# A change to a kernel

A Trainium2 kernel in raw Bass. Each change is traced through the code before it is run; then its result is given, and at the end why.

## The inputs

The reference program's inputs, by name, type and shape:

~~~text
x: float32 [16, 128, 128]
cond_256: float32 [16, 32]
fside_BxS_0: float32 [16, 128]
L0_cond_norm_w: float32 [128, 32]
L0_cond_up_w: float32 [1024, 128]
L0_cond_down_w: float32 [128, 512]
L1_cond_W_t1: float32 [128, 32]
L1_cond_b_t1: float32 [128]
L1_cond_W_t2: float32 [128, 128]
L1_cond_b_t2: float32 [128]
L1_cond_W_c: float32 [768, 128]
L1_cond_b_c: float32 [768]
L1_cond_W_qkv: float32 [384, 128]
L1_cond_b_qkv: float32 [384]
L1_cond_W_o: float32 [128, 128]
L1_cond_b_o: float32 [128]
L1_cond_W_f1: float32 [512, 128]
L1_cond_b_f1: float32 [512]
L1_cond_W_f2: float32 [128, 512]
L1_cond_b_f2: float32 [128]
L2_cond_weight: float32 [128]
L2_cond_bias: float32 [128]
L2_cond_lin_w: float32 [128, 32]
L2_cond_lin_b: float32 [128]
L3_cond_Wd: float32 [128, 128]
L3_cond_bd: float32 [128]
L3_cond_Wu: float32 [128, 128]
L3_cond_bu: float32 [128]
L3_cond_Wdd: float32 [16384, 32]
L3_cond_bdd: float32 [16384]
L3_cond_Wdu: float32 [16384, 32]
L3_cond_bdu: float32 [16384]
~~~

## The kernel

This version passes the check below. Parts that the changes do not touch are left out, as marked.

~~~python
from contextlib import ExitStack
import concourse.bass as bass
from concourse import mybir
ALU = mybir.AluOpType
ACT = mybir.ActivationFunctionType
F32 = mybir.dt.float32
BF16 = mybir.dt.bfloat16
F16 = mybir.dt.float16
AX_X = mybir.AxisListType.X
B = 16
P = 128
D = 128
FF = 512
NF = FF // D
CD = 32
NH = 16
DH = D // NH
# ... lines 18 to 23 stand in the diff
NPROD = 6
NROW = NPROD * DH
NROWM = NROW + 3
HB = NH // 2
# ... lines 28 to 32 left out
ROUND32 = 12582912.0
SM_SCALE = float(DH) ** -0.5
# ... lines 35 to 42 stand in the diff
def build_program(nc, t_in, out):
    ctx = ExitStack()
    with ctx:
# ... lines 46 to 50 left out
        s_banks = ctx.enter_context(nc.psum_tensor("s_banks", [P, 2, 512], F32))
        st_banks = ctx.enter_context(nc.psum_tensor("st_banks", [P, 2, 512], F32))
        bank7 = ctx.enter_context(nc.psum_tensor("bank7", [P, 512], F32))
        bk = [bank[0][:, :], bank[1][:, :], bank[2][:, :], s_banks[:, 0, :], s_banks[:, 1, :],
              st_banks[:, 0, :], st_banks[:, 1, :], bank7[:, :]]
        bk16 = [b.bitcast(F16) for b in bk]
        bkb = [b.bitcast(BF16) for b in bk]
        ident = sb("ident", [P, P])
# ... lines 59 to 63 left out
        wt = sb("wt", [P, NW])
# ... lines 65 to 70 left out
        condT = sb("condT", [P, B])
# ... lines 72 to 76 left out
        z1 = sb("z1", [P, 3, B])
        z2 = sb("z2", [P, 3, B])
        tanb = sb("tanb", [P, B])
        cvec = sb("cvec", [P, 6, B])
        boa1 = sb("boa1", [P, B])
        bfa2 = sb("bfa2", [P, B])
# ... lines 83 to 86 left out
        wdd_nat = sb("wdd_nat", [P, D * CD])
        wdu_nat = sb("wdu_nat", [P, D * CD])
        wdd_t = sb("wdd_t", [P, D * CD])
        wdu_t = wdd_nat
        hl_blocks = sb("hl_blocks", [P, 4, B])
# ... lines 92 to 97 left out
        x2 = sb("x2", [P, B, D])
# ... lines 99 to 115 left out
        xn = sb("xn", [P, D])
# ... lines 117 to 132 left out
        h2T = sb("h2T", [P, 2, D])
        g2T = sb("g2T", [P, 2, FF])
        fT = sb("fT", [P, D])
        x3 = sb("x3", [P, 2, D])
# ... lines 137 to 146 left out
        names = """ld_up ld_down ld_w ld_vec ld_cond ld_wdd ld_wdu ld_bias out_written ident_ready const_ready
# ... lines 148 to 152 left out
            hq_ready hqTp_done hqT_ready y_done x1_ready bn1_ready agg_ready var_ready rstd1_ready shift_ready
            xn_ready h1Tp_done h1T_ready qkv_done qk_ready split_part split_ready dup_ready kp_done qp_done kst_ready
            qst_ready s_done max_ready max_part m_ready q2_done q2_ready st_done probs_ready pv_done den_ready o_ready
            op_done oT_ready yp_done yT_ready y2_done x2_ready bn2_ready agg2_ready var2_ready rstd2_ready
            xn2_ready h2Tp_done h2T_ready f1_done g2_ready f2_done fT_ready f3_done x3_ready bn3_ready
            mv3_ready ve3_ready rstd3_ready xn3_ready xn3T_done outT_ready wnow_ready dn_done dT_ready up_done
            fin_ready pool_began stack_ready""".split()
        s = {n: sem(n) for n in names}
        s_x = [sem(f"ld_x{g}") for g in range(B // GROUP)]
# ... lines 162 to 175 stand in the diff
            return min(t + 1, B) if isinstance(t, int) else t + 1
        def col(ap, t):
            return ap[:, t] if isinstance(t, int) else ap[:, bass.ds(t, 1)]
        def tile(ap, t):
            return ap[:, t, :] if isinstance(t, int) else ap[:, bass.ds(t, 1), :].rearrange("p o d -> p (o d)")
        def pcol(ap, t):
            return ap[:, t:t + 1] if isinstance(t, int) else ap[:, bass.ds(t, 1)]
        def vec(r, n=1):
            return wt[:, VEC + r:VEC + r + n]
        block = ctx.enter_context(nc.Block())
        @block.sync
        def _(sp):
# ... lines 188 to 197 left out
            sp.dma_start(nat3(QKV, 3), rows(t_in["L1_cond_W_qkv"])).then_inc(s["ld_w"], 16)
            sp.dma_start(nat[:, WO:WO + D], t_in["L1_cond_W_o"]).then_inc(s["ld_w"], 16)
# ... lines 200 to 226 left out
        def _(pool):
            pool.memset(ident[:, :], 0.0).then_inc(s["const_ready"], 1)
# ... lines 229 to 233 left out
            pool.memset(stack[:, :, :, :, :], 0.0).then_inc(s["stack_ready"], 1)
            pool.memset(hl_blocks[:, :, :], 0.0).then_inc(s["stack_ready"], 1)
            pool.wait_ge(s["stack_ready"], 2)
            pool.memset(stack[:, :, 1, :, NROW:NROWM], 1.0).then_inc(s["stack_ready"], 1)
            pool.memset(vaug[:, :, :, :], 1.0).then_inc(s["stack_ready"], 1)
# ... lines 239 to 242 left out
            def quantise(t, lo):
                if on(t, lo, 2):
                    u = t - 2
                    i = (lo - 2) % 2
                    upto(pool, "hqTp_done", u - 1)
                    pool.wait_ge(s["qs_ready"], u + 1)
                    pool.sem_inc(s["pool_began"], 1)
# ... lines 250 to 275 stand in the diff
                pool.tensor_tensor(rstd[:, c], vtmp[:, 4, c], neghalf[:, c], ALU.pow).then_inc(s["rstd2_ready"], 1)
            def adapter(t, lo):
                if on(t, lo, 5):
                    i = (lo - 5) % 2
                    u = t - 5
                    pool.wait_ge(s["dw_ready"], 8)
# ... lines 282 to 284 left out
                    pool.tensor_tensor(wd_now[:, i, :], tile(wd_b, u), wd_base[:, :], ALU.add).then_inc(s["wnow_ready"], 1)
                    pool.tensor_tensor(wu_now[:, i, :], tile(wu_b, u), wu_base[:, :], ALU.add).then_inc(s["wnow_ready"], 1)
# ... lines 287 to 294 left out
        def _(pe):
            pe.wait_ge(s["ident_ready"], 1)
            def turn(b, c0, n=4, rows=P):
                for j in range(n):
                    mm = pe.transpose(bk[b][:, j * D:j * D + rows], nat[0:rows, c0 + j * D:c0 + (j + 1) * D],
                                      ident[0:rows, 0:rows])
                mm.then_inc(s["natT_done"], 1)
            pe.wait_ge(s["ld_cond"], 16 * 4)
            pe.transpose(bk[3][:, 0:B], cond4[:, :, :].rearrange("b q h -> b (q h)"), ident[0:B, 0:B])
            for j, w in enumerate((wt1_nat, normw_nat, linw_nat)):
                mm = pe.transpose(bk[3][0:CD, (j + 1) * D:(j + 2) * D], w[:, :], ident[:, :])
            mm.then_inc(s["small_done"], 1)
            pe.wait_ge(s["ld_up"], 16)
            turn(0, 0)
            turn(1, 512)
            pe.wait_ge(s["small_ready"], 2)
            for j in (1, 0, 2):
                mm = pe.matmul(bk[4][:, j * B:(j + 1) * B], small[:, j, :], condT[0:CD, :], start=True, stop=True)
            mm.then_inc(s["vec1_done"], 1)
# ... lines 314 to 336 stand in the diff
                    pe.wait_ge(s["hT_ready"], u + 1)
                    if lo - 2 >= 2:
                        pe.wait_ge(s["hid_ready"], u - 1)
                    for j in (1, 0):
                        mm = pe.matmul(bk[(1, 3)[j] + i], hT[:, i, :], wt[:, UP + j * FF:UP + (j + 1) * FF],
                                       start=True, stop=True)
                    mm.then_inc(s["u_done"], 1)
                if on(t, lo, 0):
                    pe.wait_ge(s["h0_ready"], t + 1)
                    upto(pe, "hT_ready", t)
                    pe.transpose(bk[0][:, 0:P], h0[:, lo % 2, :], ident[:, :]).then_inc(s["hTp_done"], 1)
# ... lines 348 to 353 stand in the diff
                                       start=(c == 0), stop=(c == NF - 1))
                    mm.then_inc(s["y_done"], 1)
# ... lines 356 to 390 stand in the diff
                for j in range(8):
                    mm = pe.matmul(bk[DW_BANK[n]][:, j * 64:(j + 1) * 64],
                                   w[:, :].rearrange("p (a l) -> p l a", l=32)[:, 8 * k + j, :], blocks,
                                   start=True, stop=True)
                mm.then_inc(s["dw_done"], 1)
# ... lines 396 to 399 left out
            def values(u, slot, hf):
                pe.wait_ge(s["probs_ready"], 2 * u + hf + 1)
                v = vaug[:, slot, :, :].rearrange("p h w -> p (h w)")
                for j, c, ch in heads(hf):
                    w = slice((2 * ch + j) * VW, (2 * ch + j) * VW + VN)
                    mm = pe.matmul(bk[7][:, w], probs[:, hf, j, c, :], v[:, w], start=True, stop=True)
                mm.then_inc(s["pv_done"], 1)
            def rows_of(j, n):
                return slice(ROW * j, ROW * j + n)
            def stacked(b, i, which, done):
                for c in range(NCH):
                    mm = pe.transpose(bkb[b][:, c * P:(c + 1) * P],
                                      stack[:, i, which, 2 * c:2 * c + 2, :].rearrange("p h r -> p (h r)"), identb[:, :])
                mm.then_inc(s[done], 1)
            def plain_scores(u, i, hf):
                upto(pe, "max_ready", 2 * u + hf)
                for j, c, ch in heads(hf):
                    r = rows_of(j, NROW)
                    mm = pe.matmul(s_banks[:, j, c * P:(c + 1) * P], qst[r, ch, :], kst[r, i, ch, :],
                                   start=True, stop=True)
                mm.then_inc(s["s_done"], 1)
            def turned_scores(u, i, hf):
                upto(pe, "probs_ready", 2 * u + hf)
                for j, c, ch in heads(hf):
                    r = rows_of(j, NROWM)
                    mm = pe.matmul(st_banks[:, j, c * P:(c + 1) * P], kst[r, i, ch, :], qst2[r, ch, :],
                                   start=True, stop=True)
# ... lines 427 to 432 stand in the diff
                    stacked(1, (lo - 2) % 4, 0, "qp_done")
                if on(t, lo, 0):
                    pe.wait_ge(s["xn_ready"], t + 1)
                    if lo >= 4:
                        pe.wait_ge(s["x2_ready"], t - 3)
                    pe.transpose(bk[0][:, 0:P], xn[:, :], ident[:, :]).then_inc(s["h1Tp_done"], 1)
# ... lines 439 to 446 stand in the diff
                    pe.wait_ge(s["m_ready"], b + 1)
                    pe.wait_ge(s["kst_ready"], min(t - 1, B) if isinstance(t, int) else t - 1)
                    stacked(2, (lo - 3) % 4, 0, "q2_done")
                if on(t, lo, 0):
                    pe.wait_ge(s["h1T_ready"], t + 1)
                    if lo == 1:
                        pe.wait_ge(s["qk_ready"], 2)
# ... lines 454 to 481 stand in the diff
                if on(t, lo, 3):
                    if lo == 3:
                        pe.wait_ge(s["dw_ready"], 4)
                    pe.wait_ge(s["q2_ready"], b + 1)
                    turned_scores(b, (lo - 3) % 2, 0)
                if on(t, lo, 4):
                    pe.wait_ge(s["yT_ready"], c + 1)
# ... lines 489 to 511 stand in the diff
                    u, i = t - 6, (lo - 6) % 2
# ... lines 513 to 515 left out
                if on(t, lo, 1):
# ... lines 517 to 520 left out
                    for c in range(NF):
                        mm = pe.matmul(bk[1 + i][:, c * P:(c + 1) * P], wt[:, WF1 + c * D:WF1 + (c + 1) * D], h2T[:, i, :],
                                       start=True, stop=True)
                    mm.then_inc(s["f1_done"], 1)
# ... lines 525 to 536 stand in the diff
                    upto(pe, "outT_ready", u)
                    pe.transpose(bk[5][:, 0:P], xn3[:, i, :], ident[:, :]).then_inc(s["xn3T_done"], 1)
                if on(t, lo, 6):
                    u, i = t - 6, (lo - 6) % 2
                    pe.wait_ge(s["dT_ready"], u + 1)
# ... lines 542 to 548 stand in the diff
            act.dma_start(normw_nat[:, :], t_in["L0_cond_norm_w"]).then_inc(s["ld_cond"], 16)
            act.dma_start(wt1_nat[:, :], t_in["L1_cond_W_t1"]).then_inc(s["ld_cond"], 16)
# ... lines 551 to 564 stand in the diff
                    act.wait_ge(s["rinv_ready"], t // GROUP + 1 if isinstance(t, int) else B // GROUP)
                    if lo >= 2:
                        act.wait_ge(s["hTp_done"], t - 1)
                    act.activation(h0[:, lo % 2, :], tile(x, t), ACT.Copy, scale=pcol(rinv, t)).then_inc(s["h0_ready"], 1)
# ... lines 569 to 572 left out
                if on(t, lo, 0):
                    act.wait_ge(s["hTp_done"], t + 1)
                    act.activation(hT[:, lo % 2, :], bk[0][:, 0:P], ACT.Copy, scale=pcol(scale0, t)).then_inc(s["hT_ready"], 1)
                if on(t, lo, 4):
# ... lines 577 to 595 stand in the diff
                k = n % 4
                act.copy(dst[:, 8 * k:8 * k + 8, :, :], bk[DW_BANK[n]].rearrange("p (l q b) -> p l q b", l=8, q=4)
                         ).then_inc(s["dw_ready"], 1)
            def attend(t, lo):
                b, c = t - 3, t - 4
# ... lines 601 to 606 stand in the diff
                    act.activation(xn[:, :], tile(x1, t), ACT.Identity, bias=pcol(shift, t), scale=pcol(rstd, t)
                                   ).then_inc(s["xn_ready"], 1)
                if on(t, lo, 2):
                    act.wait_ge(s["qp_done"], t - 2 + 1)
                    act.copy(qst[:, :, :].rearrange("p c k -> p (c k)"), bkb[1]).then_inc(s["qst_ready"], 1)
                if on(t, lo, 0):
                    act.wait_ge(s["h1Tp_done"], t + 1)
                    act.activation(h1T[:, :], bk[0][:, 0:P], ACT.Identity, bias=pcol(cvec[:, B1, :], t),
                                   scale=pcol(cvec[:, G1, :], t)).then_inc(s["h1T_ready"], 1)
                def exps(hf):
                    act.wait_ge(s["st_done"], 2 * b + hf + 1)
                    upto(act, "pv_done", 2 * b + hf - 1)
                    act.activation(probs[:, hf].rearrange("p j c q -> p j (c q)"), st_banks[:, :, :], ACT.Exp,
                                   scale=SM_SCALE).then_inc(s["probs_ready"], 1)
                if on(t, lo, 4):
                    act.wait_ge(s["op_done"], c + 1)
                    act.copy(oT[:, :], bk[0][:, 0:P]).then_inc(s["oT_ready"], 1)
                    act.wait_ge(s["yp_done"], c + 1)
                    act.activation(yT[:, :], bk[0][:, 0:P], ACT.Identity, bias=pcol(boa1, c),
                                   scale=pcol(cvec[:, A1, :], c)).then_inc(s["yT_ready"], 1)
                if on(t, lo, 3):
# ... lines 628 to 641 stand in the diff
                    act.wait_ge(s["dn_done"], u + 1)
# ... lines 643 to 649 stand in the diff
                    act.wait_ge(s["xn3T_done"], u + 1)
                    act.activation(outT[:, i, :], bk[5][:, 0:P], ACT.Identity, bias=pcol(c2[:, 1, :], u), scale=w2[:, :]
                                   ).then_inc(s["outT_ready"], 1)
                if on(t, lo, 1):
# ... lines 654 to 657 left out
                    for c in range(NF):
# ... lines 659 to 665 stand in the diff
            def squares(g):
                c = slice(GROUP * g, GROUP * (g + 1))
                dve.wait_ge(s_x[g], 16)
                dve.tensor_tensor(x1[:, c, :], x[:, c, :], x[:, c, :], ALU.mult).then_inc(s["ssq_ready"], 1)
                dve.wait_ge(s["ssq_ready"], 2 * g + 1)
                dve.tensor_reduce(ssq[:, 0, c], x1[:, c, :], AX_X, ALU.add).then_inc(s["ssq_ready"], 1)
                dve.wait_ge(s["ssq_ready"], 2 * g + 2)
                dve.tensor_scalar(ssq[:, 1, c], ssq[:, 0, c], 1.0 / D, 1e-6, ALU.mult, ALU.add).then_inc(s["ms_ready"], 1)
            dve.wait_ge(s["ident_ready"], 1)
            dve.tensor_copy(ident16[:, :], ident[:, :]).then_inc(s["ident16_ready"], 1)
            dve.tensor_copy(identb[:, :], ident[:, :]).then_inc(s["ident16_ready"], 1)
# ... lines 677 to 681 left out
            dve.tensor_copy(condT[:, :], bk[3][:, 0:B]).then_inc(s["small_ready"], 1)
            dve.tensor_copy(small[:, :, :].rearrange("p a d -> p (a d)"), bk[3][0:CD, D:4 * D]).then_inc(s["small_ready"], 1)
            dve.wait_ge(s["natT_done"], 1)
            dve.tensor_copy(wt[:, 0:512], bk[0]).then_inc(s["upT_ready"], 1)
            dve.wait_ge(s["vec1_done"], 1)
            dve.tensor_scalar(scale0[:, :], bk[4][:, B:2 * B], 1.0, None, ALU.add).then_inc(s["scale0_ready"], 1)
            dve.tensor_copy(z1[:, 2, :], bk[4][:, 0:B])
            dve.tensor_copy(z2[:, 1, :], bk[4][:, 2 * B:3 * B]).then_inc(s["z1_ready"], 1)
# ... lines 690 to 696 stand in the diff
            dve.tensor_scalar(down_q[:, :], down_nat[:, :], wmean[:, 2:3], ROUND32, ALU.mult, ALU.add
                              ).then_inc(s["wround_ready"], 1)
            dve.wait_ge(s["wround_ready"], 2)
# ... lines 700 to 718 stand in the diff
                dve.tensor_tensor(vtmp[:, 0, c], me, mo, ALU.add)
                dve.tensor_tensor(vtmp[:, 1, c], me, mo, ALU.subtract)
                dve.tensor_tensor(vtmp[:, 2, c], bnst[:, c, 2], bnst[:, c, 5], ALU.add).then_inc(s[agg], 1)
                dve.wait_ge(s[agg], 2 * n + 1)
                dve.tensor_scalar(negmean[:, c], vtmp[:, 0, c], -0.5, None, ALU.mult)
                dve.tensor_tensor(vtmp[:, 3, c], vtmp[:, 1, c], vtmp[:, 1, c], ALU.mult)
                dve.tensor_scalar(vtmp[:, 5, c], vtmp[:, 2, c], 1.0 / D, 1e-5, ALU.mult, ALU.add).then_inc(s[agg], 1)
                dve.wait_ge(s[agg], 2 * n + 2)
# ... lines 727 to 733 stand in the diff
                    u, i = t - 2, (lo - 2) % 2
# ... lines 735 to 737 left out
                    dve.tensor_tensor(hid[:, i, :], bk[1 + i], gate[:, i, :], ALU.mult).then_inc(s["hid_ready"], 1)
                if on(t, lo, 5):
                    u = t - 5
                    dve.wait_ge(s["y_done"], u + 1)
                    dve.scalar_tensor_tensor(out=tile(x1, u), in0=bk[6][:, 0:D], scalar=pcol(osc, u), in1=tile(x, u),
                                             op0=ALU.mult, op1=ALU.add).then_inc(s["x1_ready"], 1)
                if on(t, lo, 2):
                    u, i = t - 2, (lo - 2) % 2
                    dve.wait_ge(s["hid_ready"], u + 1)
                    dve.tensor_reduce(amax[:, i:i + 1], hid[:, i, :], AX_X, ALU.max, apply_absolute_value=True
                                      ).then_inc(s["amax_ready"], 1)
                if on(t, lo, 5):
                    u = t - 5
                    dve.wait_ge(s["x1_ready"], u + 1)
                    dve.bn_stats(tile(bnst, u), tile(x1, u)).then_inc(s["bn1_ready"], 1)
                if on(t, lo, 2):
                    u, i = t - 2, (lo - 2) % 2
                    dve.wait_ge(s["amax_ready"], u + 1)
                    dve.tensor_scalar(s127[:, i:i + 1], amax[:, i:i + 1], 1e-5, 1.0 / 127.0, ALU.max, ALU.mult
                                      ).then_inc(s["s127_ready"], 1)
                    dve.wait_ge(s["s127_ready"], u + 1)
# ... lines 759 to 769 stand in the diff
                    dve.tensor_scalar(c2[:, 0, :], tanb[:, :], vec(R_L2B), vec(R_L2W), ALU.add, ALU.mult
                                      ).then_inc(s["c2_ready"], 1)
                    dve.wait_ge(s["th1_ready"], 3)
# ... lines 773 to 788 stand in the diff
                                      ).then_inc(s["cvec_ready"], 1)
                    dve.wait_ge(s["vecT_ready"], 2)
                    dve.scalar_tensor_tensor(out=wd_base[:, :], in0=wt[:, BDD:BDD + D], scalar=0.1, in1=wt[:, WD:WD + D],
# ... lines 792 to 808 stand in the diff
                    dve.wait_ge(s["kp_done"], a + 1)
                    dve.tensor_copy(kst[:, (lo - 2) % 2].rearrange("p c k -> p (c k)"), bkb[2]).then_inc(s["kst_ready"], 1)
                if on(t, lo, 4):
                    dve.wait_ge(s["pv_done"], 2 * c + 2)
                    o_v = bk[7][:, 0:NH * VW].rearrange("p (h d) -> p h d", d=VW)
                    dve.reciprocal(rden[:, :], o_v[:, :, DH]).then_inc(s["den_ready"], 1)
                    dve.wait_ge(s["den_ready"], c + 1)
                    dve.tensor_tensor(o_tok[:, :].rearrange("p (h d) -> p h d", d=DH), o_v[:, :, 0:DH],
                                      rden[:, :].unsqueeze(2).broadcast_to([P, NH, DH]), ALU.mult).then_inc(s["o_ready"], 1)
                if on(t, lo, 3):
                    dve.wait_ge(s["q2_done"], b + 1)
                    dve.tensor_copy(qst2[:, :, :].rearrange("p c k -> p (c k)"), bkb[2]).then_inc(s["q2_ready"], 1)
                if on(t, lo, 0):
                    dve.wait_ge(s["qkv_done"], t + 1)
                    dve.tensor_tensor(qk[:, :, :].rearrange("p a d -> p (a d)"), bk[1][:, 0:2 * D], bqkv[:, 0:2 * D],
                                      ALU.add).then_inc(s["qk_ready"], 1)
# ... lines 825 to 836 left out
                    dve.tensor_tensor(tile(x2, c), bk[0][:, 0:D], tile(x1, c), ALU.add).then_inc(s["x2_ready"], 1)
# ... lines 838 to 858 left out
                if on(t, lo, 4):
                    dve.wait_ge(s["x2_ready"], c + 2)
                    dve.bn_stats(tile(bnst, c), tile(x2, c)).then_inc(s["bn2_ready"], 1)
                if on(t, lo, 2):
                    dve.wait_ge(s["max_ready"], 2 * a + 2)
# ... lines 864 to 867 left out
                    dve.wait_ge(s["max_part"], 3 * a + 2)
# ... lines 869 to 885 stand in the diff
                        dve.wait_ge(s["rstd2_ready"], 2)
                    dve.tensor_scalar(xn[:, :], tile(x2, t), pcol(negmean, t), pcol(rstd, t), ALU.add, ALU.mult
                                      ).then_inc(s["xn2_ready"], 1)
                if on(t, lo, 4):
                    u, i = t - 4, (lo - 4) % 2
                    upto(dve, "xn3T_done", u - 1)
                    dve.wait_ge(s["rstd3_ready"], u + 1)
                    dve.tensor_scalar(xn3[:, i, :], x3[:, i, :], mv3[:, i, 0:1], rstd3[:, i:i + 1], ALU.subtract, ALU.mult
                                      ).then_inc(s["xn3_ready"], 1)
# ... lines 895 to 901 stand in the diff
                    dve.wait_ge(s["bn3_ready"], u + 1)
                    dve.bn_aggr(mv3[:, i, :], st3[:, i, :]).then_inc(s["mv3_ready"], 1)
                    dve.wait_ge(s["mv3_ready"], u + 1)
                    dve.tensor_scalar(ve3[:, i:i + 1], mv3[:, i, 1:2], 1e-5, None, ALU.add).then_inc(s["ve3_ready"], 1)
                if on(t, lo, 6):
# ... lines 907 to 913 stand in the diff
        'L1_cond_b_f2', 'L2_cond_weight', 'L2_cond_bias', 'L2_cond_lin_w', 'L2_cond_lin_b', 'L3_cond_Wd',
# ... lines 915 to 930 left out
~~~

## The check

Each version is built for the chip and then run in the instruction-level simulator with its race detector on. The run must end, and the outputs must be finite and agree with the reference within bounds. A version can fail by a data race, a semaphore race, a deadlock, NaN or inf, wrong values, a read of memory that it has not written, or a refusal by the build. The simulator fills memory that was never written with NaN and refuses most reads of bytes that still belong to an earlier tile.

## Change 1, to the kernel above

~~~diff
--- before.py
+++ after.py
@@ -18,6 +18,7 @@
 GROUP = 4
 FAST = (8, 4)
 DEEP = (8, 4)
+AHEAD = 2
 WIDE = (4, 4)
 ROW = 64
 NCH = NH // 2
@@ -35,8 +36,8 @@
 UP, QKV, WO, WF1, WF2 = 0, 1024, 1408, 1536, 2048
 WC, WT2, WD, WU, BDD, BDU, VEC = 2560, 3328, 3456, 3584, 3712, 3840, 3968
 NW = 4096
-DW_BANK = (3, 4, 5, 6, 3, 4, 1, 2)
-STAT_PARTS = (slice(0, 12), slice(12, B))
+DW_BANK = (3, 5, 6, 7, 6, 7, 5, 6)
+STAT_PARTS = (slice(0, B // 2), slice(B // 2, B))
 R_FSIDE, R_BT1, R_BT2, R_BC, R_BO, R_BF1, R_BF2, R_L2W, R_L2B, R_LINB, R_BD, NVEC = (
     0, 16, 17, 18, 24, 25, 29, 30, 31, 32, 33, 34)
 G1, B1, G2, B2, A1, A2 = range(6)
@@ -162,14 +163,18 @@
         def upto(eng, name, n):
             if not isinstance(n, int) or n > 0:
                 eng.wait_ge(s[name], n)
-        def pipeline(eng, step, lag, first, unroll):
-            for t in range(first):
+        def pipeline(eng, step, lag, first, unroll, begun=0, then=None):
+            for t in range(begun, first):
                 step(t, t)
             with eng.Fori(0, (B - first) // unroll) as turn:
                 for i in range(unroll):
                     step(turn * unroll + (first + i), first + i)
             for t in range(B, B + lag):
                 step(t, t)
+                if then and t >= B + AHEAD:
+                    then(t - B - AHEAD, t - B - AHEAD)
+        def at(t, *steps):
+            return isinstance(t, int) and t in steps
         def on(t, lo, lag):
             return lo >= lag and not (isinstance(t, int) and t - lag >= B)
         def counted(t):
@@ -250,26 +255,30 @@
                     pool.tensor_scalar(hq[:, i, :], hid[:, i, :], qs[:, i:i + 1], ROUND16, ALU.mult, ALU.add
                                        ).then_inc(s["hq_ready"], 1)
             pipeline(pool, quantise, 2, *FAST)
-            for n, c in enumerate(STAT_PARTS):
+            def attention_norm(n):
+                c = STAT_PARTS[n]
                 pool.wait_ge(s["var_ready"], n + 1)
                 pool.tensor_tensor(rstd[:, c], vtmp[:, 4, c], neghalf[:, c], ALU.pow).then_inc(s["rstd1_ready"], 1)
                 pool.wait_ge(s["rstd1_ready"], n + 1)
                 pool.tensor_tensor(shift[:, c], negmean[:, c], rstd[:, c], ALU.mult).then_inc(s["shift_ready"], 1)
+            attention_norm(0)
             def duplicate(t, lo):
+                if at(t, 3):
+                    attention_norm(1)
                 if on(t, lo, 0):
                     i = lo % 4
                     pool.wait_ge(s["split_ready"], t + 1)
                     pool.sem_inc(s["pool_began"], 1)
                     q, k = stack32[:, i, 0], stack32[:, i, 1]
                     w = DH // 2
-                    def at(a, n):
+                    def piece(a, n):
                         return a[:, :, n * w:(n + 1) * w]
                     def twice(a, n):
-                        return at(a, n).unsqueeze(2).broadcast_to([P, NH, 2, w])
+                        return piece(a, n).unsqueeze(2).broadcast_to([P, NH, 2, w])
                     pool.tensor_copy(q[:, :, 3 * w:7 * w].rearrange("p h (r c) -> p h r c", r=2)[:, :, :, 0:w], twice(q, 0))
-                    pool.tensor_copy(at(q, 1), at(q, 4))
+                    pool.tensor_copy(piece(q, 1), piece(q, 4))
                     pool.tensor_copy(k[:, :, w:3 * w].rearrange("p h (r c) -> p h r c", r=2), twice(k, 0))
-                    pool.tensor_copy(at(k, 3), at(k, 4)).then_inc(s["dup_ready"], 1)
+                    pool.tensor_copy(piece(k, 3), piece(k, 4)).then_inc(s["dup_ready"], 1)
             pipeline(pool, duplicate, 0, *WIDE)
             for n, c in enumerate(STAT_PARTS):
                 pool.wait_ge(s["var2_ready"], n + 1)
@@ -314,23 +323,14 @@
             pe.wait_ge(s["dsum_ready"], 1)
             pe.wait_ge(s["const_ready"], 3)
             pe.matmul(bk[2][:, 0:1], ones[:, :], wmean[:, 0:1], start=True, stop=True).then_inc(s["dtot_done"], 1)
-            pe.wait_ge(s["ld_w"], 16 * 7)
-            turn(6, 1024)
-            turn(7, 1536)
-            pe.wait_ge(s["small_ready"], 2)
-            turn(3, 2048)
             pe.wait_ge(s["down16_ready"], 1)
             pe.wait_ge(s["ident16_ready"], 2)
             for c in range(NF):
                 mm = pe.transpose(bk16[5][:, c * D:(c + 1) * D], down_t16[:, c * D:(c + 1) * D], ident16[:, :])
             mm.then_inc(s["downT_done"], 1)
+            pe.wait_ge(s["upT_ready"], 2)
             pe.wait_ge(s["wmean_ready"], 1)
-            turn(2, 2560)
             pe.wait_ge(s["z1_ready"], 1)
-            turn(4, 3072)
-            pe.wait_ge(s["upT_ready"], 2)
-            pe.wait_ge(s["downT_ready"], 1)
-            pe.wait_ge(s["wts_ready"], 5)
             def mlp_a(t, lo):
                 if on(t, lo, 2):
                     u, i = t - 2, (lo - 2) % 2
@@ -348,6 +348,9 @@
                 if on(t, lo, 5):
                     u, i = t - 5, (lo - 5) % 2
                     pe.wait_ge(s["hqT_ready"], u + 1)
+                    if lo == 5:
+                        pe.wait_ge(s["downT_ready"], 1)
+                        pe.wait_ge(s["wts_ready"], 4)
                     upto(pe, "x1_ready", u)
                     for c in range(NF):
                         mm = pe.matmul(bk[6][:, 0:D], hqT[:, i, c * D:(c + 1) * D], down_wT[:, c, :],
@@ -356,35 +359,35 @@
                 if on(t, lo, 4):
                     u, i = t - 4, (lo - 4) % 2
                     pe.wait_ge(s["hq_ready"], u + 1)
+                    if lo == 4:
+                        pe.wait_ge(s["downT_ready"], 1)
                     upto(pe, "hqT_ready", u)
                     for c in range(NF):
                         mm = pe.transpose(bk16[5][:, c * D:(c + 1) * D], hq[:, i, c * D:(c + 1) * D], ident16[:, :])
                     mm.then_inc(s["hqTp_done"], 1)
-                if isinstance(t, int) and t == B:
+                if at(t, 0):
+                    pe.wait_ge(s["ld_w"], 16 * 7)
+                if at(t, 0, 1, 2, 3, 4):
+                    upto(pe, "wts_ready", t - 1)
+                    turn((7, 6)[t % 2], 1024 + 512 * t)
+                if at(t, 5):
                     pe.wait_ge(s["ld_vec"], 16 * 14)
+                    pe.wait_ge(s["wts_ready"], 5)
                     turn(7, WC + 1024, 3)
                     pe.transpose(bk[7][:, 3 * D:3 * D + NVEC], nat[0:NVEC, VEC:VEC + D], ident[0:NVEC, 0:NVEC]
                                  ).then_inc(s["natT_done"], 1)
-                if isinstance(t, int) and t == B + 2:
-                    pe.wait_ge(s["hT_ready"], B)
+                if at(t, 7):
+                    pe.wait_ge(s["vecT_ready"], 2)
                     pe.wait_ge(s["s1_ready"], 1)
-                    pe.matmul(bk[0][:, 0:B], wt[:, WT2:WT2 + D], z1[:, 2, :], start=True, stop=True
+                    pe.matmul(bk[7][:, 0:B], wt[:, WT2:WT2 + D], z1[:, 2, :], start=True, stop=True
                               ).then_inc(s["vec2_done"], 1)
-                if isinstance(t, int) and t == B + 3:
-                    pe.wait_ge(s["vecT_ready"], 2)
+                if at(t, B + 1):
+                    pe.wait_ge(s["z2_ready"], 1)
                     pe.wait_ge(s["s2_ready"], 1)
                     for j in range(6):
                         mm = pe.matmul(bk[7][:, j * B:(j + 1) * B], wt[:, WC + j * D:WC + (j + 1) * D], z2[:, 2, :],
                                        start=True, stop=True)
                     mm.then_inc(s["cvec_done"], 1)
-            pipeline(pe, mlp_a, 5, *FAST)
-            pe.wait_ge(s["hid_ready"], B)
-            pe.wait_ge(s["x1_ready"], B)
-            pe.wait_ge(s["hqT_ready"], B)
-            pe.wait_ge(s["z2_ready"], 1)
-            pe.wait_ge(s["cvec_ready"], 1)
-            pe.wait_ge(s["hl_ready"], 1)
-            pe.wait_ge(s["wddt_ready"], 1)
             blocks = hl_blocks[:, :, :].rearrange("p q b -> p (q b)")
             def adapter_weights(n):
                 w, k = (wdd_t, wdu_t)[n // 4], n % 4
@@ -427,6 +430,16 @@
                 mm.then_inc(s["st_done"], 1)
             def attend(t, lo):
                 a, b, c = t - 2, t - 3, t - 4
+                if at(t, 0):
+                    pe.wait_ge(s["hT_ready"], B)
+                    pe.wait_ge(s["hid_ready"], B)
+                if at(t, 1):
+                    pe.wait_ge(s["hl_ready"], 1)
+                    pe.wait_ge(s["wddt_ready"], 1)
+                    pe.wait_ge(s["hqT_ready"], B)
+                if at(t, 2):
+                    pe.wait_ge(s["x1_ready"], B)
+                    pe.wait_ge(s["cvec_ready"], 1)
                 if on(t, lo, 2):
                     pe.wait_ge(s["dup_ready"], a + 1)
                     pe.wait_ge(s["qk_ready"], 2 * min(t, B) if isinstance(t, int) else 2 * t)
@@ -439,8 +452,8 @@
                 if on(t, lo, 2):
                     upto(pe, "q2_ready", min(t - 3, B) if isinstance(t, int) else t - 3)
                     stacked(2, (lo - 2) % 4, 1, "kp_done")
-                if lo < 2:
-                    adapter_weights(2 * lo)
+                if at(t, 1, 2):
+                    adapter_weights(2 * t - 2)
                 if on(t, lo, 4):
                     values(c, lo % 4, 1)
                 if on(t, lo, 3):
@@ -454,28 +467,16 @@
                     upto(pe, "qst_ready", t - 1)
                     pe.matmul(bk[1][:, 0:3 * D], h1T[:, :], wt[:, QKV:QKV + 3 * D], start=True, stop=True
                               ).then_inc(s["qkv_done"], 1)
-                if isinstance(t, int) and t == B + 2:
-                    pe.wait_ge(s["max_ready"], 2 * B)
-                    pe.wait_ge(s["wddt_ready"], 2)
-                    adapter_weights(4)
-                if isinstance(t, int) and t == B + 3:
-                    pe.wait_ge(s["qst_ready"], B)
-                    adapter_weights(6)
                 if on(t, lo, 4):
                     pe.wait_ge(s["o_ready"], c + 1)
                     pe.wait_ge(s["h1T_ready"], counted(t))
                     pe.transpose(bk[0][:, 0:P], o_tok[:, :], ident[:, :]).then_inc(s["op_done"], 1)
                 if on(t, lo, 2):
                     if lo == 2:
-                        pe.wait_ge(s["dw_ready"], 2)
+                        pe.wait_ge(s["dw_ready"], 1)
                     pe.wait_ge(s["kst_ready"], a + 1)
                     pe.wait_ge(s["qst_ready"], a + 1)
                     plain_scores(a, (lo - 2) % 2, 0)
-                if isinstance(t, int) and t == B + 2:
-                    adapter_weights(5)
-                if isinstance(t, int) and t == B + 3:
-                    pe.wait_ge(s["q2_ready"], B)
-                    adapter_weights(7)
                 if on(t, lo, 4):
                     pe.wait_ge(s["oT_ready"], c + 1)
                     pe.matmul(bk[0][:, 0:P], wt[:, WO:WO + D], oT[:, :], start=True, stop=True).then_inc(s["yp_done"], 1)
@@ -489,23 +490,38 @@
                     pe.transpose(bk[0][:, 0:P], yT[:, :], ident[:, :]).then_inc(s["y2_done"], 1)
                 if on(t, lo, 2):
                     plain_scores(a, (lo - 2) % 2, 1)
-                if lo < 2:
-                    adapter_weights(2 * lo + 1)
+                if at(t, 1, 2):
+                    adapter_weights(2 * t - 1)
                 if on(t, lo, 3):
                     turned_scores(b, (lo - 3) % 2, 1)
                     upto(pe, "o_ready", b)
                     values(b, (lo - 3) % 4, 0)
-            pipeline(pe, attend, 4, *WIDE)
-            pe.wait_ge(s["probs_ready"], 2 * B)
-            pe.wait_ge(s["x2_ready"], B + 1)
-            pe.wait_ge(s["dw_ready"], 8)
             def mlp_c(t, lo):
+                if at(t, 0):
+                    pe.wait_ge(s["max_ready"], 2 * B)
+                if at(t, 1):
+                    pe.wait_ge(s["qst_ready"], B)
+                    pe.wait_ge(s["probs_ready"], 2 * B)
+                    pe.wait_ge(s["wddt_ready"], 2)
+                if at(t, 2):
+                    pe.wait_ge(s["q2_ready"], B)
+                    pe.wait_ge(s["o_ready"], B)
+                if at(t, 3):
+                    pe.wait_ge(s["x2_ready"], B + 1)
+                if at(t, 4):
+                    pe.wait_ge(s["dw_ready"], 5)
+                if at(t, 5):
+                    pe.wait_ge(s["dw_ready"], 7)
+                if at(t, 6):
+                    pe.wait_ge(s["dw_ready"], 8)
+                if at(t, 1, 2, 3, 4):
+                    adapter_weights(t + 3)
                 if on(t, lo, 3):
                     u, i = t - 3, (lo - 3) % 2
                     pe.wait_ge(s["g2_ready"], u + 1)
                     upto(pe, "fT_ready", u)
                     for c in range(NF):
-                        mm = pe.matmul(bk[3][:, 0:P], wt[:, WF2 + c * D:WF2 + (c + 1) * D], g2T[:, i, c * P:(c + 1) * P],
+                        mm = pe.matmul(bk[4][:, 0:P], wt[:, WF2 + c * D:WF2 + (c + 1) * D], g2T[:, i, c * P:(c + 1) * P],
                                        start=(c == 0), stop=(c == NF - 1))
                     mm.then_inc(s["f2_done"], 1)
                 if on(t, lo, 6):
@@ -525,12 +541,12 @@
                 if on(t, lo, 0):
                     pe.wait_ge(s["xn2_ready"], t + 1)
                     upto(pe, "h2T_ready", t)
-                    pe.transpose(bk[0][:, 0:P], xn[:, :], ident[:, :]).then_inc(s["h2Tp_done"], 1)
+                    pe.transpose(bk[3][:, 0:P], xn[:, :], ident[:, :]).then_inc(s["h2Tp_done"], 1)
                 if on(t, lo, 3):
                     u = t - 3
                     pe.wait_ge(s["fT_ready"], u + 1)
                     upto(pe, "x3_ready", u)
-                    pe.transpose(bk[4][:, 0:P], fT[:, :], ident[:, :]).then_inc(s["f3_done"], 1)
+                    pe.transpose(bk[0][:, 0:P], fT[:, :], ident[:, :]).then_inc(s["f3_done"], 1)
                 if on(t, lo, 5):
                     u, i = t - 5, (lo - 5) % 2
                     pe.wait_ge(s["xn3_ready"], u + 1)
@@ -542,7 +558,9 @@
                     upto(pe, "fin_ready", u)
                     pe.matmul(bk[7][:, 0:D], dT[:, :], wu_now[:, i, :], start=True, stop=False)
                     pe.matmul(bk[7][:, 0:D], outT[:, i, :], ident[:, :], start=False, stop=True).then_inc(s["up_done"], 1)
-            pipeline(pe, mlp_c, 6, *DEEP)
+            pipeline(pe, mlp_a, 5, *FAST, then=attend)
+            pipeline(pe, attend, 4, *WIDE, begun=5 - AHEAD, then=mlp_c)
+            pipeline(pe, mlp_c, 6, *DEEP, begun=4 - AHEAD)
         @block.scalar
         def _(act):
             act.dma_start(cond4[:, :, :], t_in["cond_256"].unsqueeze(1).broadcast_to([B, 4, CD])).then_inc(s["ld_cond"], 16)
@@ -551,14 +569,8 @@
             act.dma_start(linw_nat[:, :], t_in["L2_cond_lin_w"]).then_inc(s["ld_cond"], 16)
             act.wait_ge(s["natT_done"], 2)
             act.copy(wt[:, 512:1024], bk[1]).then_inc(s["upT_ready"], 1)
-            act.wait_ge(s["natT_done"], 4)
-            act.copy(wt[:, 1536:2048], bk[7]).then_inc(s["wts_ready"], 1)
-            act.wait_ge(s["natT_done"], 5)
-            act.copy(wt[:, 2048:2560], bk[3]).then_inc(s["wts_ready"], 1)
             act.wait_ge(s["downT_done"], 1)
             act.copy(down_wT[:, :, :].rearrange("p c d -> p (c d)"), bk16[5][:, 0:FF]).then_inc(s["downT_ready"], 1)
-            act.wait_ge(s["natT_done"], 6)
-            act.copy(wt[:, 2560:3072], bk[2]).then_inc(s["wts_ready"], 1)
             act.wait_ge(s["scale0_ready"], 1)
             def mlp_a(t, lo):
                 if on(t, lo, 0):
@@ -577,19 +589,21 @@
                     i = (lo - 4) % 2
                     act.wait_ge(s["hqTp_done"], t - 4 + 1)
                     act.activation(hqT[:, i, :], bk16[5][:, 0:FF], ACT.Copy, bias=-ROUND16).then_inc(s["hqT_ready"], 1)
-                if isinstance(t, int) and t == B:
+                if at(t, 0, 1, 2, 3, 4):
+                    act.wait_ge(s["natT_done"], t + 3)
+                    act.copy(wt[:, 1024 + 512 * t:1536 + 512 * t], bk[(7, 6)[t % 2]]).then_inc(s["wts_ready"], 1)
+                if at(t, 5):
                     act.wait_ge(s["natT_done"], 9)
                     act.copy(wt[:, VEC:VEC + NVEC], bk[7][:, 384:384 + NVEC]).then_inc(s["vecT_ready"], 1)
                     act.copy(wt[:, 3584:3968], bk[7][:, 0:384]).then_inc(s["vecT_ready"], 1)
-                if isinstance(t, int) and t == B + 1:
+                if at(t, 6):
                     act.wait_ge(s["z1_ready"], 3)
                     act.wait_ge(s["vecT_ready"], 1)
                     act.activation(z1[:, 1, :], z1[:, 0, :], ACT.Tanh, scale=0.5).then_inc(s["th1_ready"], 1)
                     act.activation(tanb[:, :], z2[:, 1, :], ACT.Tanh, bias=vec(R_LINB)).then_inc(s["th1_ready"], 1)
-                if isinstance(t, int) and t == B + 2:
+                if at(t, B):
                     act.wait_ge(s["z2_ready"], 1)
                     act.activation(z2[:, 1, :], z2[:, 0, :], ACT.Tanh, scale=0.5).then_inc(s["th2_ready"], 1)
-            pipeline(act, mlp_a, 4, *FAST)
             def adapter_out(n):
                 act.wait_ge(s["dw_done"], n + 1)
                 dst = (wd_b, wu_b)[n // 4][:, :, :].rearrange("p b (q l) -> p l q b", q=4)
@@ -601,6 +615,8 @@
                 if on(t, lo, 0):
                     if lo == 0:
                         act.wait_ge(s["shift_ready"], 1)
+                        act.wait_ge(s["cvec_ready"], 1)
+                        act.wait_ge(s["aux_ready"], 2)
                     if isinstance(t, int) is False or t >= STAT_PARTS[0].stop:
                         act.wait_ge(s["shift_ready"], 2)
                     upto(act, "h1Tp_done", t)
@@ -628,14 +644,14 @@
                     exps(0)
                 if on(t, lo, 3):
                     exps(1)
-                for n in {0: (0,), 1: (1, 2), 2: (3,), B + 2: (4, 5), B + 3: (6, 7)}.get(t if isinstance(t, int) else None, ()):
-                    adapter_out(n)
-            pipeline(act, attend, 4, *WIDE)
+                if at(t, 1, 2):
+                    adapter_out(2 * t - 2)
+                    adapter_out(2 * t - 1)
             def mlp_c(t, lo):
                 if on(t, lo, 3):
                     u = t - 3
                     act.wait_ge(s["f2_done"], u + 1)
-                    act.activation(fT[:, :], bk[3][:, 0:P], ACT.Identity, bias=pcol(bfa2, u),
+                    act.activation(fT[:, :], bk[4][:, 0:P], ACT.Identity, bias=pcol(bfa2, u),
                                    scale=pcol(cvec[:, A2, :], u)).then_inc(s["fT_ready"], 1)
                 if on(t, lo, 6):
                     u = t - 6
@@ -643,7 +659,7 @@
                     act.activation(dT[:, :], bk[6][:, 0:P], ACT.Relu, bias=vec(R_BD)).then_inc(s["dT_ready"], 1)
                 if on(t, lo, 0):
                     act.wait_ge(s["h2Tp_done"], t + 1)
-                    act.activation(h2T[:, lo % 2, :], bk[0][:, 0:P], ACT.Identity, bias=pcol(cvec[:, B2, :], t),
+                    act.activation(h2T[:, lo % 2, :], bk[3][:, 0:P], ACT.Identity, bias=pcol(cvec[:, B2, :], t),
                                    scale=pcol(cvec[:, G2, :], t)).then_inc(s["h2T_ready"], 1)
                 if on(t, lo, 5):
                     u, i = t - 5, (lo - 5) % 2
@@ -659,7 +675,11 @@
                         a = act.activation(g2T[:, i, c * P:(c + 1) * P], bk[1 + i][:, c * P:(c + 1) * P],
                                            ACT.Gelu_apprx_tanh, bias=vec(R_BF1 + c))
                     a.then_inc(s["g2_ready"], 1)
-            pipeline(act, mlp_c, 6, *DEEP)
+                if at(t, 2, 3, 4, 5):
+                    adapter_out(t + 2)
+            pipeline(act, mlp_a, 4, *FAST, then=attend)
+            pipeline(act, attend, 4, *WIDE, begun=4 - AHEAD, then=mlp_c)
+            pipeline(act, mlp_c, 6, *DEEP, begun=4 - AHEAD)
         @block.vector
         def _(dve):
             dve.sem_inc(s["x2_ready"], 1)
@@ -690,7 +710,6 @@
             dve.wait_ge(s["dtot_done"], 1)
             dve.tensor_scalar(wmean[:, 1:2], bk[2][:, 0:1], 1.0 / (D * FF), 1e-5, ALU.mult, ALU.max
                               ).then_inc(s["wmean_ready"], 1)
-            squares(1)
             dve.wait_ge(s["wmean_ready"], 1)
             dve.reciprocal(wmean[:, 2:3], wmean[:, 1:2]).then_inc(s["wround_ready"], 1)
             dve.wait_ge(s["wround_ready"], 1)
@@ -700,19 +719,6 @@
             dve.tensor_scalar(down_nat[:, :], down_q[:, :], -ROUND32, 1.0, ALU.add, ALU.min).then_inc(s["wround_ready"], 1)
             dve.wait_ge(s["wround_ready"], 3)
             dve.tensor_scalar(down_t16[:, :], down_nat[:, :], -1.0, None, ALU.max).then_inc(s["down16_ready"], 1)
-            squares(2)
-            dve.wait_ge(s["natT_done"], 3)
-            dve.tensor_copy(wt[:, 1024:1536], bk[6]).then_inc(s["wts_ready"], 1)
-            squares(3)
-            dve.wait_ge(s["natT_done"], 7)
-            dve.tensor_copy(wt[:, 3072:3584], bk[4]).then_inc(s["wts_ready"], 1)
-            dve.wait_ge(s["stack_ready"], 4)
-            for q in range(4):
-                r = slice(CD * q, CD * q + CD)
-                d = dve.tensor_scalar(hl_blocks[r, q, :], condT[r, :], 0.1, None, ALU.mult)
-            d.then_inc(s["hl_ready"], 1)
-            dve.wait_ge(s["ld_wdd"], 16)
-            dve.transpose(wdd_t[:, :], wdd_nat[:, :]).then_inc(s["wddt_ready"], 1)
             def aggregate(n, agg, var):
                 c = STAT_PARTS[n]
                 me, mo = bnst[:, c, 1], bnst[:, c, 4]
@@ -727,7 +733,12 @@
                 dve.scalar_tensor_tensor(out=vtmp[:, 4, c], in0=vtmp[:, 3, c], scalar=0.25, in1=vtmp[:, 5, c],
                                          op0=ALU.mult, op1=ALU.add).then_inc(s[var], 1)
             def mlp_a(t, lo):
-                if isinstance(t, int) and t == B + 1:
+                if at(t, 0):
+                    squares(1)
+                if at(t, 1):
+                    squares(2)
+                    squares(3)
+                if at(t, B):
                     dve.wait_ge(s["bn1_ready"], STAT_PARTS[0].stop)
                     aggregate(0, "agg_ready", "var_ready")
                 if on(t, lo, 2):
@@ -759,11 +770,17 @@
                     dve.reciprocal(qs[:, i:i + 1], s127[:, i:i + 1]).then_inc(s["qs_ready"], 1)
                     dve.tensor_scalar(pcol(osc, u), s127[:, i:i + 1], wmean[:, 1:2], None, ALU.mult
                                       ).then_inc(s["osc_ready"], 1)
-                if isinstance(t, int) and t == B:
+                if at(t, 3):
+                    dve.wait_ge(s["stack_ready"], 4)
+                    for q in range(4):
+                        r = slice(CD * q, CD * q + CD)
+                        d = dve.tensor_scalar(hl_blocks[r, q, :], condT[r, :], 0.1, None, ALU.mult)
+                    d.then_inc(s["hl_ready"], 1)
+                if at(t, 6):
                     dve.wait_ge(s["vecT_ready"], 1)
                     dve.tensor_scalar(z1[:, 0, :], z1[:, 2, :], vec(R_BT1), None, ALU.add).then_inc(s["z1_ready"], 1)
                     dve.tensor_scalar(w2[:, :], vec(R_L2W), vec(R_L2W), None, ALU.mult).then_inc(s["z1_ready"], 1)
-                if isinstance(t, int) and t == B + 1:
+                if at(t, 7):
                     dve.wait_ge(s["th1_ready"], 2)
                     dve.scalar_tensor_tensor(out=z1[:, 2, :], in0=z1[:, 1, :], scalar=1.0, in1=z1[:, 0, :],
                                              op0=ALU.add, op1=ALU.mult).then_inc(s["th1_ready"], 1)
@@ -773,16 +790,17 @@
                     dve.tensor_scalar(z1[:, 2, :], z1[:, 2, :], 0.5, None, ALU.mult).then_inc(s["s1_ready"], 1)
                     dve.wait_ge(s["c2_ready"], 1)
                     dve.tensor_scalar(c2[:, 1, :], c2[:, 0, :], vec(R_L2B), None, ALU.add).then_inc(s["c2_ready"], 1)
-                if isinstance(t, int) and t == B + 2:
+                if at(t, B):
                     dve.wait_ge(s["vec2_done"], 1)
-                    dve.scalar_tensor_tensor(out=z2[:, 0, :], in0=bk[0][:, 0:B], scalar=vec(R_BT2), in1=vec(R_FSIDE, B),
+                    dve.scalar_tensor_tensor(out=z2[:, 0, :], in0=bk[7][:, 0:B], scalar=vec(R_BT2), in1=vec(R_FSIDE, B),
                                              op0=ALU.add, op1=ALU.add).then_inc(s["z2_ready"], 1)
+                if at(t, B + 1):
                     dve.wait_ge(s["th2_ready"], 1)
                     dve.scalar_tensor_tensor(out=z2[:, 2, :], in0=z2[:, 1, :], scalar=1.0, in1=z2[:, 0, :],
                                              op0=ALU.add, op1=ALU.mult).then_inc(s["th2_ready"], 1)
                     dve.wait_ge(s["th2_ready"], 2)
                     dve.tensor_scalar(z2[:, 2, :], z2[:, 2, :], 0.5, None, ALU.mult).then_inc(s["s2_ready"], 1)
-                if isinstance(t, int) and t == B + 3:
+                if at(t, B + 2):
                     dve.wait_ge(s["cvec_done"], 1)
                     dve.tensor_tensor(cvec[:, :, :], bk[7][:, 0:6 * B].rearrange("p (j b) -> p j b", b=B),
                                       vec(R_BC, 6).unsqueeze(2).broadcast_to([P, 6, B]), ALU.add
@@ -792,17 +810,23 @@
                                              op0=ALU.mult, op1=ALU.add).then_inc(s["base_ready"], 1)
                     dve.scalar_tensor_tensor(out=wu_base[:, :], in0=wt[:, BDU:BDU + D], scalar=0.1, in1=wt[:, WU:WU + D],
                                              op0=ALU.mult, op1=ALU.add).then_inc(s["base_ready"], 1)
-                if isinstance(t, int) and t == B + 4:
                     dve.wait_ge(s["cvec_ready"], 1)
                     dve.tensor_scalar(boa1[:, :], cvec[:, A1, :], vec(R_BO), None, ALU.mult).then_inc(s["aux_ready"], 1)
                     dve.tensor_scalar(bfa2[:, :], cvec[:, A2, :], vec(R_BF2), None, ALU.mult).then_inc(s["aux_ready"], 1)
-            pipeline(dve, mlp_a, 5, *FAST)
-            dve.wait_ge(s["bn1_ready"], B)
-            aggregate(1, "agg_ready", "var_ready")
-            dve.wait_ge(s["ld_bias"], 32)
+                half = D * CD // 2
+                if at(t, B + 2):
+                    dve.wait_ge(s["ld_wdd"], 16)
+                    dve.transpose(wdd_t[:, 0:half], wdd_nat[:, 0:half])
+                if at(t, B + 3):
+                    dve.transpose(wdd_t[:, half:], wdd_nat[:, half:]).then_inc(s["wddt_ready"], 1)
             def attend(t, lo):
                 a, b, c = t - 2, t - 3, t - 4
-                if isinstance(t, int) and t == B:
+                if at(t, 0):
+                    dve.wait_ge(s["ld_bias"], 32)
+                if at(t, 3):
+                    dve.wait_ge(s["bn1_ready"], B)
+                    aggregate(1, "agg_ready", "var_ready")
+                if at(t, B):
                     dve.wait_ge(s["bn2_ready"], STAT_PARTS[0].stop)
                     aggregate(0, "agg2_ready", "var2_ready")
                 if on(t, lo, 2):
@@ -869,17 +893,18 @@
                     dve.tensor_copy(m[1], nmr[:, :]).then_inc(s["max_part"], 1)
                     dve.wait_ge(s["max_part"], 3 * a + 3)
                     dve.tensor_tensor(m[2], nmr[:, :], m[1], ALU.subtract).then_inc(s["m_ready"], 1)
-                if isinstance(t, int) and t == B:
+                if at(t, B):
                     dve.wait_ge(s["ld_wdu"], 16)
                     dve.wait_ge(s["wddt_ready"], 1)
                     dve.transpose(wdu_t[:, 0:D * CD // 2], wdu_nat[:, 0:D * CD // 2])
-                if isinstance(t, int) and t == B + 1:
+                if at(t, B + 1):
                     dve.transpose(wdu_t[:, D * CD // 2:], wdu_nat[:, D * CD // 2:]).then_inc(s["wddt_ready"], 1)
-            pipeline(dve, attend, 4, *WIDE)
-            dve.wait_ge(s["bn2_ready"], B)
-            aggregate(1, "agg2_ready", "var2_ready")
-            dve.wait_ge(s["rstd2_ready"], 1)
             def mlp_c(t, lo):
+                if at(t, 0):
+                    dve.wait_ge(s["rstd2_ready"], 1)
+                if at(t, 3):
+                    dve.wait_ge(s["bn2_ready"], B)
+                    aggregate(1, "agg2_ready", "var2_ready")
                 if on(t, lo, 0):
                     upto(dve, "h2Tp_done", t)
                     if isinstance(t, int) is False or t >= STAT_PARTS[0].stop:
@@ -895,7 +920,7 @@
                 if on(t, lo, 3):
                     u, i = t - 3, (lo - 3) % 2
                     dve.wait_ge(s["f3_done"], u + 1)
-                    dve.tensor_tensor(x3[:, i, :], bk[4][:, 0:D], tile(x2, u), ALU.add).then_inc(s["x3_ready"], 1)
+                    dve.tensor_tensor(x3[:, i, :], bk[0][:, 0:D], tile(x2, u), ALU.add).then_inc(s["x3_ready"], 1)
                     dve.wait_ge(s["x3_ready"], u + 1)
                     dve.bn_stats(st3[:, i, :], x3[:, i, :]).then_inc(s["bn3_ready"], 1)
                     dve.wait_ge(s["rstd2_ready"], 1)
@@ -907,7 +932,9 @@
                     u = t - 6
                     dve.wait_ge(s["up_done"], u + 1)
                     dve.tensor_tensor(tile(x, u), bk[7][:, 0:D], bu_row[:, :], ALU.add).then_inc(s["fin_ready"], 1)
-            pipeline(dve, mlp_c, 6, *DEEP)
+            pipeline(dve, mlp_a, 5, *FAST, then=attend)
+            pipeline(dve, attend, 4, *WIDE, begun=5 - AHEAD, then=mlp_c)
+            pipeline(dve, mlp_c, 6, *DEEP, begun=4 - AHEAD)
 _INS = ['x', 'cond_256', 'fside_BxS_0', 'L0_cond_norm_w', 'L0_cond_up_w', 'L0_cond_down_w', 'L1_cond_W_t1',
         'L1_cond_b_t1', 'L1_cond_W_t2', 'L1_cond_b_t2', 'L1_cond_W_c', 'L1_cond_b_c', 'L1_cond_W_qkv',
         'L1_cond_b_qkv', 'L1_cond_W_o', 'L1_cond_b_o', 'L1_cond_W_f1', 'L1_cond_b_f1', 'L1_cond_W_f2',
~~~

### Trace

1. Hunks in order.
 - Constants: `AHEAD = 2`, `DW_BANK = (3, 5, 6, 7, 6, 7, 5, 6)`, `STAT_PARTS` split at 8.
 - `pipeline` gains `begun` and `then`; `at` is new.
 - Pool: `attention_norm(0)` before `duplicate`, `attention_norm(1)` in `duplicate` 3; the inner `at` becomes `piece`.
 - PE: the weight turns move into `mlp_a` 0..5 on banks 7/6; vec2 goes to bank 7 at t=7, cvec to t=17; stage-boundary waits move into `attend` 0..2 and `mlp_c` 0..6; adapter matmuls go to `attend` 1,2 and `mlp_c` 1..4; f2 uses bank 4, h2Tp bank 3, f3 bank 0.
 - ACT: matching copies and `adapter_out` calls; new waits on `cvec_ready` and `aux_ready`.
 - DVE: squares, `hl_blocks`, the conditioning chain, the `wdd` transpose and the aggregates move into steps.

2. Does every step run exactly once? PE and DVE `mlp_a` have lag 5, so the tail is t=16..20 and `then(t - 18)` runs attend 0,1,2; `begun=5 - AHEAD` is 3. ACT has lag 4: tail 16..19, attend 0,1, begun 2. `attend` has tail 16..19, so mlp_c 0,1 run and begun is 2 on all three. The highest early `at` step is 7 in `mlp_a` (first 8), 3 in `attend` (first 4) and 6 in `mlp_c` (first 8), so none falls inside a Fori. No step is lost or doubled.

3. Preamble banks. Does mlp_a write a bank still being read? Banks 0/1 are read by the two upT copies, and `pe.wait_ge(s["upT_ready"], 2)` covers them. Bank 2 is covered by `wmean_ready`, bank 3 by `small_ready` 2 before vec1, and bank 4 by `z1_ready` 1, carried by the last DVE reader. Bank 5 holds downT, and the `lo == 4` wait on `downT_ready` precedes the first hqTp. Each first use is covered.

4. Weight turns. natT_done is 2 after the preamble, 3..7 after t=0..4, then 8 and 9 at t=5; ACT waits `t + 3` and then 9. Banks run 7,6,7,6,7: at t=2 PE waits wts_ready 1, at t=3 wts_ready 2, and at t=5 wts_ready 5. Bank 6 is taken by y at t=5 after `wts_ready` 4, which includes the t=3 copy. `wts_ready` now has ACT as its sole incrementer, so its counts name definite copies. Columns reach 1024+512*5=3584, where the t=5 turn begins.

5. Conditioning chain, as a deadlock question. ACT t=6 waits z1_ready 3, from DVE t=6. That DVE step needs PE t=6 and the gate of ACT t=6, both issued before the ACT wait. DVE t=7 waits th1_ready 2; PE t=7 waits `s1_ready` after its own u and y matmuls, which DVE t=7 needs first. Bank 7 is free for vec2 because `vecT_ready` 2 follows both ACT reads. At 16: vec2, z2 and ACT tanh; at 17: s2, then PE cvec on bank 7, after DVE has read vec2 (`z2_ready`). At 18 DVE reads cvec. The chain moves forward only.

6. Squares: groups 1..3 now come at DVE t=0 and 1. These steps have no lag-2 work ahead of them, and h0 of group 1 is first needed at t=4. The x1 scratch they write is overwritten by the real x1 only from t=5 on the same queue. The lines computing `rinv` are left out, but the printed ms_ready supply comes before any DVE wait on later stages.

7. Crossing to attend. PE order is mlp_a 18, attend 0, mlp_a 19, attend 1, mlp_a 20, attend 2. ACT attend 0 waits shift_ready 1 (aggregate(0) at DVE t=16, bn1_ready 8, already past) and cvec/aux from DVE mlp_a 18, which precedes DVE attend 0. PE attend 0 takes bank 0 after hT_ready 16 and bank 1 after hid_ready 16. PE attend 1 needs wddt_ready 1 from DVE mlp_a 19, behind DVE attend 0, which needs only PE attend 0. hqT_ready 16 comes from ACT mlp_a 19, fed by PE mlp_a 19. PE attend 2 needs x1_ready 16 from DVE mlp_a 20, fed by PE mlp_a 20. No cycle.

8. First adapter half. n=0..3 use banks 3,5,6,7. Bank 3 is free after hid_ready 16, because the gate read precedes hid. Bank 5 is free after hqT_ready 16, bank 6 after x1_ready 16, bank 7 after cvec_ready. Could plain scores hit bank 3 while ACT drains it? `if lo == 2` waits `dw_ready` 1, which is n=0; bank 4 has no adapter. At lo 3 turned scores (banks 5,6) and then values (bank 7) wait dw_ready 4, supplied at the end of ACT attend 2. The lowered count 1 matches the new bank list. The Trainium skill's PSUM page calls two engines on one bank and quadrant a collision, and these waits keep them apart.

9. Second statistics half. DVE aggregate(1) opens attend 3 after bn1_ready 16; Pool `attention_norm(1)` opens duplicate 3; ACT in the loop waits shift_ready 2 at t=4. PE attend 3 needs only dup_ready 2, so Pool's stop at duplicate 3 blocks nothing that DVE's aggregate needs. bnst columns 0..7 are overwritten by bn2 only from attend 4; columns 8..15 are already consumed.

10. Crossing to mlp_c. mlp_c 0 follows attend 18. Is xn overwritten while PE reads it? DVE writes xn after its qk of token 15, which waits qkv_done 16, itself behind the h1T of that transpose; closed. Bank 3 for h2Tp waits max_ready 32. Bank 1 waits qst_ready 16, bank 2 waits q2_ready 16, bank 0 for f3 waits x2_ready 17, and bank 4 is covered by max_ready 32.

11. Second adapter half: n=4 bank 6 (probs_ready 32), n=5 bank 7 (o_ready 16), n=6 bank 5 (probs_ready 32), n=7 bank 6 (dw_ready 5, the drain of n=4). xn3T on bank 5 at t=5 waits dw_ready 7; dn on bank 6 and up on bank 7 at t=6 wait dw_ready 8. wddt_ready 2 comes from DVE attend 17. ACT drains n=4..7 at the ends of mlp_c 2..5, one step after PE produces each.

12. Pool `adapter` at t=5 waits dw_ready 8. Could that starve ACT mlp_c 5, which supplies the eighth? ACT 5 needs xn3T of u=0 (DVE step 4), h2T of t=5 (DVE's xn2, ahead of its xn3) and PE step 5, whose own wait is dw_ready 7. None needs rstd3 of a later token. The Pool lines after the wnow writes are left out; the printed dependences hold for a lag of 3 or 4.

13. rstd reuse: Pool rewrites rstd[0:8] after var2_ready 1, reached through bn2 of those tokens, hence after ACT's xn reads. DVE mlp_c 0 waits rstd2_ready 1, and tokens from 8 wait 2. Aggregate(1) at mlp_c 3 writes only columns 8..15, while xn2 has read columns 0..2.

14. Same-engine neighbours: the `wdd` transpose is split in halves with the increment on the second, on a FIFO queue. wdu overwrites wdd_nat only after wddt_ready 1.

15. Weighing: no printed line gives a fault. The riskiest new access is the plain scores on bank 3 right after adapter n=0, closed by `pe.wait_ge(s["dw_ready"], 1)`; next is bank 6 reused by n=7, closed by `dw_ready` 5. Buffer aliasing in omitted lines remains unseen. The forecast is that the version passes.

Verdict before the run: it passes the check (chance of passing: 82 in 100).

### Result

The version passed the check.

## Why change 1 passed

A near version failed with a data race:

~~~text
RaceCondition: Single-core race (core 0)
READ(cvec) without proper synchronization with prior op WRITE(cvec) which is DVE instruction #155, but this READ is only synchronized with DVE instructions through #152.
Prior Instruction I-3223 : DVE TensorTensor wait:S[cvec_done]>=1 out=[dt.float32@cvec_set:[[96, 128], [1, 96]]] in=[dt.float32@bank7_set:[[512, 128], [1, 96]], dt.float32@wt_set+3986:[[4096, 128], [1, 6], [0, 16]]] op=AluOpType.add  update:S[cvec_ready]++1
[cut]
~~~

From that version to this one:

~~~diff
--- before.py
+++ after.py
@@ -616,4 +616,6 @@
                     if lo == 0:
                         act.wait_ge(s["shift_ready"], 1)
+                        act.wait_ge(s["cvec_ready"], 1)
+                        act.wait_ge(s["aux_ready"], 2)
                     if isinstance(t, int) is False or t >= STAT_PARTS[0].stop:
                         act.wait_ge(s["shift_ready"], 2)
@@ -813,8 +815,8 @@
                     dve.tensor_scalar(bfa2[:, :], cvec[:, A2, :], vec(R_BF2), None, ALU.mult).then_inc(s["aux_ready"], 1)
                 half = D * CD // 2
-                if at(t, B + 3):
+                if at(t, B + 2):
                     dve.wait_ge(s["ld_wdd"], 16)
                     dve.transpose(wdd_t[:, 0:half], wdd_nat[:, 0:half])
-                if at(t, B + 4):
+                if at(t, B + 3):
                     dve.transpose(wdd_t[:, half:], wdd_nat[:, half:]).then_inc(s["wddt_ready"], 1)
             def attend(t, lo):
~~~

The weak point is the first read of `cvec` by ACT. In `attend` 0, `h1T` takes its bias and scale from `cvec[:, B1, :]` and `cvec[:, G1, :]`. DVE writes `cvec` in `mlp_a` step 18, but the `shift_ready` 1 that ACT waits for descends from `aggregate(0)` at step 16, before that write.

The earlier kernel was protected through PE: `pe.wait_ge(s["cvec_ready"], 1)` stood before all of `attend`, so `h1Tp_done` carried the order. The change moves that wait to PE's `attend` 2, too late for `attend` 0. The new `act.wait_ge(s["cvec_ready"], 1)` restores it.

The near version lacked this wait and the `aux_ready` one. Its message names the DVE write of `cvec` that increments `cvec_ready`, and a read synchronised only through DVE #152, short of #155. The reader is not named; likely it is ACT's first `h1T`. The deciding rule comes from the message and the code: a read by another engine needs a wait chain that synchronises it with the writing engine's instructions at least through the write.

The other differing lines close a second hazard, which the near version also held but its message does not report. With the last transpose at `B + 4`, `wddt_ready` would follow DVE's wait for `y_done` 16, which PE issues in `mlp_a` 20, after its own `wddt_ready` wait in `attend` 1: a likely deadlock.

On a chip. No chip run of this version is shown, and a pass in the simulator leaves that open.

The trace in hindsight. Step 7 decided it: it lists ACT's `cvec_ready` and `aux_ready` waits and places their source, DVE step 18, correctly. It uses them only to rule out a cycle; it never asks whether `cvec` could be read early, and step 15 names bank 3 as the riskiest place instead.

Step 5, "At 16: vec2": PE issues the vec2 matmul at step 7; at 16 DVE reads it. Step 7, "needs only PE attend 0": DVE `attend` 0 also waits `ld_bias` 32. Neither affects the forecast.

Steps 5, 6, 8 and 12 lean partly on left-out lines: the gate, `rinv`, and Pool's `rstd3` work. The pass settles those doubts for the simulator alone.

To carry over. When a stage-boundary wait on one engine is moved into a later step, list the other engines whose reads were ordered only through that wait, and check that each now has a wait reaching the write itself.
